# A change to a kernel

A Trainium2 kernel in raw Bass. Each change is traced through the code before it is run; then its result is given, and at the end why.

## The kernel

This version passes the check below. Parts that the changes do not touch are left out, as marked.

~~~python
from contextlib import ExitStack
import numpy as np
import concourse.bass as bass
from concourse import mybir
F32 = mybir.dt.float32
I32 = mybir.dt.int32
BF16 = mybir.dt.bfloat16
U32 = mybir.dt.uint32
U16 = mybir.dt.uint16
ALU = mybir.AluOpType
ACT = mybir.ActivationFunctionType
AX = mybir.AxisListType
P = 128
# ... lines 14 to 16 left out
        self.sem, self.unit, self.credit = sem, unit, credit
    def at(self, count):
        return count * self.unit + self.credit * self.unit
    def again(self, total):
        return Signal(self.sem, self.unit, self.credit + total)
def build(nc, L0_attn_x, L0_attn_W_pe, L0_attn_b_pe, L0_attn_stt_energy, L0_attn_W_fc, L0_attn_gamma,
# ... lines 23 to 26 left out
    NB, L, D = L0_attn_x.shape
    T = NB * L
    NT = T // P
    TPB = L // P
# ... lines 31 to 33 left out
    HG = 4
# ... lines 35 to 39 left out
    with ExitStack() as ctx:
        def sb(name, *shape, dt=F32):
            return ctx.enter_context(nc.sbuf_tensor(name, list(shape), dt))
        def signal(name, unit=1, credit=0):
# ... lines 44 to 50 left out
        X = sb("X", P, NT, D)
# ... lines 52 to 77 left out
        def view(at, *shape, dt=None):
            n = int(np.prod(shape))
            v = arena[:, at:at + n]
            if dt is not None:
                v = v.bitcast(dt)
            if len(shape) == 1:
                return v
            names = "abcdef"[:len(shape)]
            return v.rearrange(f"p ({' '.join(names)}) -> p {' '.join(names)}",
                               **{n: s for n, s in zip(names[1:], shape[1:])})
# ... lines 88 to 104 left out
        BL = 32
        NBL = L // BL
        WIN = 2 * BL
        GW = NBL * WIN
        FIRST_TAP = BL - PAD
        assert KP == BL and HG * BL == P and HD * HG == BL and FIRST_TAP >= 0
# ... lines 111 to 138 left out
        assert o + 4 * 9 * P <= 30000, o + 4 * 9 * P
        TURN, DYN, GATE, FCB, ACC = 0, (1, 4), (2, 5), 3, (6, 7)
        WQB = (1, 2, 4)
        band_dram = nc.dram_tensor("band_scratch", (NB * NG * P * GW,), F32, kind="Internal").ap()
# ... lines 143 to 197 left out
        assert o4 + 6 * QN <= 30000
# ... lines 199 to 236 left out
        NE = L1_ffn_W1.shape[0]
        VN = view(2 * T // P * D, NT, D + NE)
        VN_END = 2 * T // P * D + NT * (D + NE)
        SQ = view(VN_END, NT, 2 * D)
        o5 = VN_END + 2 * T // P * D
# ... lines 242 to 259 left out
        assert o5 <= 30000, o5
# ... lines 261 to 270 left out
        k_dram = nc.dram_tensor("k_scratch", (NB, P, L), F32, kind="Internal").ap()
        kT_dram = nc.dram_tensor("kT_scratch", (NB, D, L), F32, kind="Internal").ap()
        qT_dram = nc.dram_tensor("qT_scratch", (NB, D, L), F32, kind="Internal").ap()
# ... lines 274 to 298 left out
        GRAD_SCALE = 2.0 / (T * D)
# ... lines 300 to 313 left out
        assert 4 * L + 12 * HID <= 2 * T // P * D
# ... lines 315 to 335 left out
        assert o7 <= 30000, o7
# ... lines 337 to 364 left out
        TOPK = 2
        ROUTE_PREFIX = 15
        CAP = -(-(12 * T * TOPK) // (10 * NE))
        FCH = FF // P
        CT = -(-CAP // P)
# ... lines 370 to 376 left out
        NEK = TOPK * NE
# ... lines 378 to 380 left out
        before = sb("before", P, P)
        REGION = NE * CAP
        ROWS = TOPK * REGION
        RW = D + 3
        FR, ZR = 19, 15
        fill = view(25500, FR, RW)
        zeros = view(25500 + FR * RW, ZR * RW)
        assert o7 <= 25500
        XR = view(17000, NT, RW)
        o9 = 17000 + NT * RW
        RS, CS, PS = 7, 12, 5
        GL = view(o9, TPB, NE)
        o9 += TPB * NE
        NA = TOPK * NT
# ... lines 395 to 398 left out
        gs = view(o9, 13, TPB)
        ge = view(o9 + 13 * TPB, 3, TPB, NE)
        o9 += 13 * TPB + 3 * TPB * NE
        gk = view(o9, 4, TPB, NEK)
        gr = view(o9 + 4 * TPB * NEK, NEK)
        gp = view(o9 + 4 * TPB * NEK + NEK, TPB, TOPK)
        o9 += 4 * TPB * NEK + NEK + TPB * TOPK
        ROW = view(o9, 12, NT)
        g_stats = view(o9 + 12 * NT, TPB, 6)
        o9 += 12 * NT + TPB * 6
        assert o9 <= 30000
        run = sb("run", P, NEK)
        second_at = sb("second_at", P, NE * CT)
        minus_half = sb("minus_half", P, TPB)
        powers = sb("powers", P, 3, TPB)
        gates_apart = signal("gates_apart")
        put_at = sb("put_at", P, NA, dt=U32)
        buf_dram = nc.dram_tensor("expert_in_scratch", (ROWS, RW), F32, kind="Internal").ap()
        rt = {"raw": xT5_mm.again(NB), "lx": xT5_ready.again(NB), "logits": res_ready.again(NB), "apart": logits_shifted,
              "gated": e_exp.again(NB * NG + NT), "step": fp4_step.again(9 + 4 * NB), "prefix_mm": wqT_mm.again(2),
# ... lines 419 to 429 stand in the diff
        filled = band_in[2].again(HG * NB)
        scattered = signal("scattered", 16)
        o10 = 0
        W1_l = view(o10, 2, FF)
        W2_l = view(o10 + 2 * FF, 2, FCH, D)
        o10 += 4 * FF
        bn_l = view(o10, 2, CT, RW)
        o10 += 2 * CT * RW
        b2_l = view(o10, 2, CT, RW)
        o10 += 2 * CT * RW
        y_at = view(o10, 2, CT, dt=U32)
        o10 += 2 * CT
        y_part, y_gate = view(o10, 2, CT), view(o10 + 2 * CT, 2, CT)
        o10 += 4 * CT
        bT = view(o10, CT * P)
        o10 += CT * P
        hE = view(o10, FCH, CT * P)
        o10 += FCH * CT * P
# ... lines 448 to 455 stand in the diff
        b1_s = sb("b1_s", P, 2, FCH)
# ... lines 457 to 462 stand in the diff
        ex = {"b1s": rt["lx"].again(3), "b1_mm": wfcT_mm.again(1), "b1": silu_ready.again(NT), "tr": hqT_mm.again(NT), "bT": hqT_ready.again(NT),
              "h_mm": qkv_mm.again(NT), "gelu": sig_ready.again(NB * NG), "y_mm": down_tile.again(NT), "y": v_biased.again(NT)}
        row_split = ex["tr"].again(3)
        w_load = [kT_saved[s].again(NB // 2) for s in range(2)]
        PIECES = [(4 * q, min(4 * q + 4, CT)) for q in range(3)]
        bn_load = [qT_saved[s].again(NB // 2) for s in range(2)]
        yo_put = [signal(f"yo_put{s}", 16) for s in range(3)]
        YO_BASE, ISSUED = (1, 1, 0), (TPB, TPB, CT - 2 * TPB)
        at_ready = qk_biased.again(NT)
        at_summed = sum_sq_ready.again(NB)
        merged = k_ready
        YO_FIRST = 1
# ... lines 475 to 480 stand in the diff
            body(1, 1)
            with engine.Fori(0, 3) as i:
                for c in range(2, 10):
                    body(8 * i + c, c)
            for n in range(26, NT):
                body(n, n)
        def layernorm_stats(src, n0, n1):
            for n in range(n0, n1):
                nc.vector.bn_stats(stats[:, n, :], src[:, n, :]).then_inc(ln["stats"].sem, ln["stats"].unit)
        CHAIN_OF = {0: 1, 1: 2}
        STEPS_BEFORE = {0: 0, 1: 11}
        lot_steps = [22]
        LOTS = [(0, 24), (0, 16), (24, 32), (16, 32), (0, 24), (24, 32)]
        GN_FIRST, LN_FIRST, GN_LAST, LN_LAST, LN3_FIRST, LN3_LAST = range(6)
        assert NT == 32 and NB == 8
        def layernorm_ve(dve, r, eps, n0=0, n1=NT):
            dve.wait_ge(ln["stats"].sem, ln["stats"].at(n1))
            base = STEPS_BEFORE[r]
            mean_e, m2_e, mean_o, m2_o = (stats[:, n0:n1, f] for f in (1, 2, 4, 5))
            t0, t1, t2, t3, mu, v_e = (t[:, n0:n1] for t in (rs0, rs1, rs2, rs3, mean, ve))
# ... lines 501 to 649 left out
        assert TPB == 4
# ... lines 651 to 717 left out
        XB = X[:].rearrange("p (b c) d -> p b (c d)", b=NB)
        XNB = XN[:].rearrange("p (b c) d -> p b (c d)", b=NB)
        @block.sync
        def _(sp):
            x_v = L0_attn_x.rearrange("b (p c) d -> p b (c d)", c=TPB)
            for (lo, hi), landed in zip(X_PARTS, (x_first, x_in[0], x_in[1])):
                sp.dma_start(XB[:, lo:hi, :], x_v[:, lo:hi, :]).then_inc(landed.sem, landed.unit)
# ... lines 725 to 754 left out
            def band_load(b, g):
# ... lines 756 to 758 left out
                for j in range(HG):
                    at = j * BL * GW
                    rows_ = band_rows(b, g)[at:at + BL * (GW - 1)].rearrange("(p x) -> p x", p=BL)
                    skewed = bass.AP(rows_.tensor, rows_.offset, [[GW - 1, BL], [1, GW]])
                    sp.dma_start(landed_w[j * BL:(j + 1) * BL, g, :], skewed).then_inc(band_in[g].sem, band_in[g].unit)
            for b in range(NB):
                for g in range(NG):
                    band_save(b, g)
                    if g:
                        band_load(b, g - 1)
                band_load(b, NG - 1)
            def save(dram, staged, ready, saved, g):
                sp.wait_ge(ready.sem, ready.at(g + 1))
                sp.dma_start(dram[g:g + 1].rearrange("g p t -> (g p) t"), staged[:, g % 2, :]).then_inc(saved[g % 2].sem, saved[g % 2].unit)
            def fill_rows():
                sp.wait_ge(fill_made.sem, fill_made.at(4))
                n_filled = 0
                for r0 in range(0, REGION // (P * ZR) * P * ZR, P * ZR):
                    sp.dma_start(buf_dram[r0:r0 + P * ZR, :].rearrange("(p r) w -> p (r w)", p=P), zeros[:, 0:ZR * RW]).then_inc(filled.sem, filled.unit)
                    n_filled += 1
                rest = REGION % (P * ZR)
                sp.dma_start(buf_dram[REGION - rest:REGION, :].rearrange("(p r) w -> p (r w)", r=2), zeros[0:rest // 2, 0:2 * RW]).then_inc(filled.sem, filled.unit)
                n_filled += 1
                for r0 in range(REGION, REGION + REGION // (P * FR) * P * FR, P * FR):
                    sp.dma_start(buf_dram[r0:r0 + P * FR, :].rearrange("(p r) w -> p (r w)", p=P), fill.rearrange("p r w -> p (r w)")).then_inc(filled.sem, filled.unit)
# ... lines 784 to 790 stand in the diff
                    sp.dma_start(kT_l[:, s, :], kT_dram[bass.ds(g, 1)].rearrange("g p t -> (g p) t")).then_inc(k_load[s].sem, k_load[s].unit)
                    sp.wait_ge(tt["gV"].sem, tt["gV"].at(r * NT + (g - 1) * TPB))
                    sp.dma_start(k_l[:, s].rearrange("p c d -> p (c d)"), k_dram[bass.ds(g, 1)].rearrange("g p t -> (g p) t")).then_inc(k_load[s].sem, k_load[s].unit)
                if r:
                    for g in range(NB):
                        load_k(g, g % 2)
                        if g == 1:
                            fill_rows()
                else:
                    def saved_k(g):
                        sp.wait_ge(kT_saved[g % 2].sem, kT_saved[g % 2].at(g // 2 + 1))
                        sp.wait_ge(k_saved[g % 2].sem, k_saved[g % 2].at(g // 2 + 1))
                        load_k(g, g % 2)
                    for g in range(NB + 1):
                        if g < NB:
                            save(kT_dram, kTs, kT_ready, kT_saved, g)
                            save(qT_dram, qTs, qT_ready, qT_saved, g)
                        if g:
                            save(k_dram, kBs, kB_ready, k_saved, g - 1)
                        if g == 4:
                            sp.wait_ge(kqT_mm.sem, kqT_mm.at(4))
                            saved_k(0)
                            saved_k(1)
                    for g in range(2, NB):
                        saved_k(g)
                    for s in range(2):
                        sp.wait_ge(qT_saved[s].sem, qT_saved[s].at(NB // 2))
            sp.wait_ge(tt["gV"].sem, tt["gV"].at(STEPS * NT))
            def load_q(g, s):
                sp.wait_ge(f_ab.sem, f_ab.at((g - 1) * HC))
# ... lines 821 to 827 stand in the diff
                load_q(g, g % 2)
            sp.wait_ge(f_hr.sem, f_hr.at(NB * HC))
            sp.wait_ge(f_o.sem, f_o.at(NB))
            def load_w(e, s):
                sp.wait_ge(ex["y_mm"].sem, ex["y_mm"].at((e - 1) * 3))
                sp.dma_start(W1_l[:, s:s + 1, :], L1_ffn_W1[bass.ds(e, 1)].rearrange("e d f -> d e f")).then_inc(w_load[s].sem, w_load[s].unit)
                sp.dma_start(W2_l[:, s], L1_ffn_W2[bass.ds(e, 1)].rearrange("e (c p) d -> p (e c) d", p=P)).then_inc(w_load[s].sem, w_load[s].unit)
            def load_rows(e, s):
                sp.wait_ge(at_ready.sem, at_ready.at(e - 1))
                sp.sem_inc(waited.sem, 1)
                sp.wait_ge(merged.sem, merged.at(e - 1))
                sp.sem_inc(waited.sem, 1)
                full = (CT - 1) * P
                for k, dst in ((0, bn_l), (1, b2_l)):
                    rows = buf_dram[bass.ds(e * CAP + k * REGION, CAP), :]
                    sp.dma_start(dst[:, s, 0:CT - 1, :], rows[0:full, :].rearrange("(c p) d -> p c d", p=P)).then_inc(bn_load[s].sem, bn_load[s].unit)
                    sp.dma_start(dst[0:CL, s, CT - 1, :], rows[full:CAP, :]).then_inc(bn_load[s].sem, bn_load[s].unit)
            def turn_rows(e):
                sp.wait_ge(row_split.sem, row_split.at(3 * e))
                sp.sem_inc(waited.sem, 1)
                for q, (c0, c1) in enumerate(PIECES):
                    sp.dma_start_transpose(rowT_halves[:, c0 * P:c1 * P].bitcast(U16).rearrange("p (b t) -> p b t", t=P),
                                           row_halves[:, c0 * P:c1 * P].bitcast(U16)).then_inc(row_turned[q].sem, row_turned[q].unit)
            load_w(0, 0)
            load_w(1, 1)
            sp.wait_ge(scattered.sem, scattered.at(NA))
            for q, (c0, c1) in enumerate(PIECES):
                for k, dst in ((0, bn_l), (1, b2_l)):
                    rows = buf_dram[k * REGION:k * REGION + CAP, :]
                    whole = min(c1, CT - 1)
                    sp.dma_start(dst[:, 0, c0:whole, :], rows[c0 * P:whole * P, :].rearrange("(c p) d -> p c d", p=P)).then_inc(piece_in[q].sem, piece_in[q].unit)
                    if c1 == CT:
                        sp.dma_start(dst[0:CL, 0, CT - 1, :], rows[(CT - 1) * P:CAP, :]).then_inc(piece_in[q].sem, piece_in[q].unit)
            load_rows(1, 1)
            turn_rows(1)
            with sp.Fori(0, NE // 2 - 1) as i:
                for s in range(2):
                    load_rows(2 * i + s + 2, s)
                    load_w(2 * i + s + 2, s)
                    turn_rows(2 * i + s + 2)
            BQ = NB // NQ
# ... lines 869 to 880 stand in the diff
        @block.gpsimd
        def _(pool):
            pool.iota(inv_count[:], [[1, L]], base=1, channel_multiplier=0, allow_small_or_imprecise_dtypes=True).then_inc(made.sem, made.unit)
            pool.memset(head_rows[:], 0.0).then_inc(zeroed.sem, zeroed.unit)
            pool.memset(ident[:], 0.0).then_inc(made.sem, made.unit)
            pool.memset(own_head[:], 1.0).then_inc(made.sem, made.unit)
            pool.memset(ones[:], 1.0).then_inc(made.sem, made.unit)
            for w in (w_dyn, w_gate):
                pool.memset(w[:].rearrange("p g (j k) -> p (g j) k", k=KP)[:, :, K:], 0.0)
            pool.wait_ge(made.sem, made.at(3))
            pool.affine_select(out=ident[:], in_=ident[:], compare_op=ALU.not_equal, fill=1.0, base=0,
                                        pattern=[[-1, P]], channel_multiplier=1).then_inc(made2.sem, made2.unit)
            pool.affine_select(out=own_head[:], in_=own_head[:], compare_op=ALU.is_ge, fill=0.0, base=0,
                                        pattern=[[-HD, H]], channel_multiplier=1).then_inc(made2.sem, made2.unit)
            pool.wait_ge(made2.sem, made2.at(2))
            pool.affine_select(out=own_head[:], in_=own_head[:], compare_op=ALU.is_ge, fill=0.0, base=HD - 1,
                                        pattern=[[HD, H]], channel_multiplier=-1).then_inc(made2.sem, made2.unit)
            for q in range(8):
                pool.memset(ci_diag.rearrange("p s g i j d -> p (s g i j d)")[:, q * L:(q + 1) * L], 0.0).then_inc(conv_zero.sem, conv_zero.unit)
            pool.memset(least_scale[:], -(2.0 ** 22) * 1e-12)
# ... lines 901 to 927 left out
            pool.iota(place_base[:, NE:], [[CAP, NE]], base=REGION + CAP - 1, channel_multiplier=0, allow_small_or_imprecise_dtypes=True).then_inc(rt_made.sem, rt_made.unit)
# ... lines 929 to 934 left out
            pool.dma_start(w_proj[:, 0:D], L1_attn_proj_w).then_inc(yo_put[0].sem, yo_put[0].unit)
            pool.dma_start(b_proj[:], L1_attn_proj_b.partition_broadcast(P)).then_inc(yo_put[1].sem, yo_put[1].unit)
# ... lines 937 to 1049 left out
            def between_tiles(r, n):
                if r == 0:
                    if n == 26:
                        pool.memset(fill[:, 0:10, :], 0.0).then_inc(fill_made.sem, fill_made.unit)
                    elif n == 27:
                        pool.memset(fill[:, 10:FR, :], 0.0).then_inc(fill_made.sem, fill_made.unit)
                    elif n == 28:
                        pool.wait_ge(fill_made.sem, fill_made.at(2))
                        pool.iota(fill[:, :, D], [[0, FR]], base=T, channel_multiplier=0, allow_small_or_imprecise_dtypes=True).then_inc(fill_made.sem, fill_made.unit)
# ... lines 1059 to 1064 left out
            for r in range(STEPS):
# ... lines 1066 to 1078 left out
                if r == 0:
                    pool.wait_ge(shift_ready.sem, shift_ready.at(3 + LN3_LAST))
                    pool.wait_ge(v_biased.sem, v_biased.at(NT))
                    pool.wait_ge(yo_put[1].sem, yo_put[1].at(YO_FIRST))
# ... lines 1083 to 1091 left out
            pool.iota(XR[:, :, D], [[L, NB], [1, TPB]], base=0, channel_multiplier=TPB, allow_small_or_imprecise_dtypes=True).then_inc(ns["ident"].sem, ns["ident"].unit)
            pool.wait_ge(ns["ident"].sem, ns["ident"].at(2))
            def scatter(a):
                pool.indirect_dma_start(
                    out=buf_dram, out_offset=bass.IndirectOffsetOnAxis(ap=put_at[:, a:a + 1], axis=0),
                    in_=XR[:, a // TOPK, :], in_offset=None, bounds_check=last_row, oob_is_err=False).then_inc(scattered.sem, scattered.unit)
            pool.wait_ge(filled.sem, filled.at(N_FILLED))
            GA = TPB * TOPK
            last_row = pool.to_reg(ROWS - 1)
            for g in range(1, NB + 2):
                if g <= NB:
                    pool.wait_ge(rt["ve"].sem, rt["ve"].at(g))
                    pool.tensor_tensor(out=powers[:, 2, :], in0=powers[:, 0, :], in1=powers[:, 1, :], op=ALU.pow).then_inc(rt["inv"].sem, rt["inv"].unit)
                if g >= 2:
                    pool.wait_ge(rt["gated"].sem, rt["gated"].at(g - 1))
                    pool.wait_ge(rt["xn"].sem, rt["xn"].at(g - 1))
                    pool.wait_ge(rt["put"].sem, rt["put"].at(g - 1))
                    for a in range((g - 2) * GA, (g - 1) * GA):
                        scatter(a)
            last_pair = pool.to_reg(TOPK * T - 1)
# ... lines 1112 to 1118 stand in the diff
                    pool.indirect_dma_start(
                        out=to, out_offset=bass.IndirectOffsetOnAxis(ap=y_at[0:r, s, j:j + 1], axis=0),
                        in_=yo[0:r, q, j % 4, :], in_offset=None, bounds_check=bound, oob_is_err=False).then_inc(yo_put[q].sem, yo_put[q].unit)
        @block.scalar
        def _(act):
            by_head = bass.AP(L0_attn_W_pe.tensor, L0_attn_W_pe.offset, [[0, H], [2 * K, HD], [1, 2 * K]])
            act.dma_start(w_pe[:], by_head).then_inc(first_in.sem, first_in.unit)
            act.dma_start(w_fc[:], L0_attn_W_fc).then_inc(wfc_in.sem, wfc_in.unit)
            layernorm_root(act, 0, 0, FIRST_TILES)
            act.wait_ge(shift_ready.sem, shift_ready.at(1))
            def normalised(b):
                if not 0 <= b < NB:
                    return
                if b == FIRST_TILES // TPB:
                    act.wait_ge(shift_ready.sem, shift_ready.at(2))
                for n in range(b * TPB, (b + 1) * TPB):
                    nc.scalar.activation(XN[:, n, :], X[:, n, :], ACT.Identity, bias=shift[:, n:n + 1], scale=rstd[:, n:n + 1]).then_inc(ln["out"].sem, ln["out"].unit)
            def gate(b, g):
                if not 0 <= b < NB:
                    return
# ... lines 1139 to 1165 left out
            def diagonal(b):
# ... lines 1167 to 1173 left out
                for j in range(HG):
                    rows_ = slice(j * BL, (j + 1) * BL)
                    ins = nc.scalar.activation(ci_diag[rows_, b % 2, :, :, j, :], ci_rows[rows_, :].rearrange("p (i g d) -> p g i d", i=NBL, g=NG), ACT.Copy)
# ... lines 1177 to 1260 left out
            def summed_down(g):
                act.wait_ge(down_tile.sem, down_tile.at((g + 1) * TPB))
                nc.scalar.activation(XB[:, g, :], bank[DOWN][:], ACT.Copy).then_inc(x2_ready.sem, x2_ready.unit)
# ... lines 1264 to 1438 left out
                    scaled_tokens(g - 1)
            def scaled_rows(e, s, q):
                act.wait_ge(ex["y"].sem, ex["y"].at(3 * e + q + 1))
                for j in range(4 * q, min(4 * q + 4, CT)):
                    r = P if j < CT - 1 else CL
                    nc.scalar.activation(yo[0:r, q, j % 4, :], yo[0:r, q, j % 4, :], ACT.Copy, scale=y_gate[0:r, s, j:j + 1]).then_inc(y_scaled.sem, y_scaled.unit)
            act.wait_ge(ex["b1"].sem, ex["b1"].at(1))
            def expert(e, s):
                act.wait_ge(ex["y_mm"].sem, ex["y_mm"].at(e * 3))
                act.wait_ge(ex["b1s"].sem, ex["b1s"].at(e + 1))
                for z, (q, c) in enumerate(ROW_ORDER):
                    at, w = QS[q]
                    act.wait_ge(ex["h_mm"].sem, ex["h_mm"].at(e * FCH * 3 + z + 1))
                    nc.scalar.activation(hE[:, c, at:at + w], bank[2 + z % 3][:, 0:w], ACT.Gelu_apprx_tanh,
                                         bias=b1_s[:, s, c:c + 1]).then_inc(ex["gelu"].sem, ex["gelu"].unit)
                    if (q, c) == Y0_AFTER:
                        scaled_rows(e, s, 0)
                for q in (1, 2):
                    scaled_rows(e, s, q)
            for e in range(NE):
# ... lines 1459 to 1465 stand in the diff
            pe.wait_ge(made2.sem, made2.at(1))
            pe.wait_ge(made.sem, made.at(4))
            def turn(b):
                if not 0 <= b < NB:
                    return
                pe.wait_ge(ln["out"].sem, ln["out"].at((b + 1) * TPB))
                if b:
                    pe.wait_ge(scanned.sem, scanned.at(b))
                for j in range(TPB):
                    m = nc.tensor.transpose(bank[TURN][:].rearrange("d (p j) -> d j p", j=TPB)[:, j, :], XN[:, b * TPB + j, :], ident[:])
                m.then_inc(turned.sem, turned.unit)
            def energy_parts(b, g):
                if not 0 <= b < NB:
                    return
                n = NG * b + g
                pe.wait_ge(averaged.sem, averaged.at(b + 1))
                if n >= 2:
                    pe.wait_ge(sig_ready.sem, sig_ready.at(n - 1))
                    pe.wait_ge(dyn_ready.sem, dyn_ready.at(n - 1))
                nc.tensor.matmul(bank[DYN[g % 2]][:], w_dyn[:, g, :], ciT[:, b % 2, :], start=True, stop=True)
                nc.tensor.matmul(bank[GATE[g % 2]][:], w_gate[:, g, :], ciT[:, b % 2, :], start=True, stop=True).then_inc(gates.sem, gates.unit)
            def convolve(b, g):
# ... lines 1488 to 1494 left out
                rows_ = slice(g * BL, (g + 1) * BL)
                for z, i in enumerate([*range(0, NBL, 2), *range(1, NBL, 2)]):
                    t0, t1 = i * BL, min((i + 2) * BL, L)
                    m = nc.tensor.matmul(bank[ACC[b % 2]][rows_, t0:t1], ci_diag[:, b % 2, g, i].rearrange("p j d -> p (j d)"),
# ... lines 1499 to 1620 left out
            def turn_kq(g):
                pe.wait_ge(unit_ready.sem, unit_ready.at(g + 1))
                for part, (at_, to, done) in enumerate(((D, 6, kT_ready), (0, 7, qT_ready))):
                    if g:
                        pe.wait_ge(done.sem, done.at(g))
                    for j in range(TPB):
                        m = nc.tensor.transpose(bank[to][:, j * P:(j + 1) * P], QK[:, g * TPB + j, at_:at_ + D], ident[:])
# ... lines 1628 to 1654 left out
            for r in range(STEPS):
# ... lines 1656 to 1772 left out
                if r == 0:
                    for i in range(2):
                        pe.wait_ge(yo_put[i].sem, yo_put[i].at(YO_FIRST))
# ... lines 1776 to 1802 left out
            def projection_weights():
                pe.wait_ge(ns["upd"].sem, ns["upd"].at(3 * STEPS))
                pe.wait_ge(yo_put[0].sem, yo_put[0].at(YO_FIRST))
# ... lines 1806 to 1863 left out
            def expert(e, i, s, last=False):
                pe.wait_ge(w_load[s].sem, w_load[s].at(2 * (i + 1)))
                for z, (q, c) in enumerate(ROW_ORDER):
                    at, w = QS[q]
                    if c == 0:
                        pe.wait_ge(ex["bT"].sem, ex["bT"].at(3 * e + q + 1))
                    pe.wait_ge(ex["gelu"].sem, ex["gelu"].at(e * FCH * 3 + z + 1 - 3))
                    mm(bank[2 + z % 3][:, 0:w], W1_l[:, s, c * P:(c + 1) * P], bT[:, at:at + w]).then_inc(ex["h_mm"].sem, ex["h_mm"].unit)
                    if (q, c) == Y0_AFTER:
                        pe.wait_ge(ex["gelu"].sem, ex["gelu"].at(e * FCH * 3 + FCH))
                        out_rows(e, s, 0)
                    if (q, c) == (2, 0) and last:
                        pe.wait_ge(ex["gelu"].sem, ex["gelu"].at(e * FCH * 3 + 2 * FCH))
                        out_rows(e, s, 1)
                for q in (2,) if last else (1, 2):
                    pe.wait_ge(ex["gelu"].sem, ex["gelu"].at(e * FCH * 3 + (q + 1) * FCH))
                    out_rows(e, s, q)
# ... lines 1881 to 1888 left out
            with pe.Fori(0, NE // 2 - 1) as i:
                for s in range(2):
                    expert(2 * i + s, i, s)
            expert(NE - 2, NE // 2 - 1, 0)
            expert(NE - 1, NE // 2 - 1, 1, last=True)
            pe.wait_ge(ex["bT"].sem, ex["bT"].at(3 * NE))
        @block.vector
        def _(dve):
# ... lines 1897 to 2000 left out
            def first_sum(b):
                dve.wait_ge(xbeta_ready.sem, xbeta_ready.at(b + 1))
                dve.wait_ge(gamma_applied.sem, gamma_applied.at(b + 1))
                nc.vector.tensor_tensor(XB[:, b, :], XNB[:, b, :], XB[:, b, :], ALU.add).then_inc(x1_ready.sem, x1_ready.unit)
# ... lines 2005 to 2234 left out
            def moments(g):
                base = RS * g
                dve.wait_ge(f_o.sem, f_o.at(g + 1))
                tiles = slice(g * TPB, (g + 1) * TPB)
                TT(X[:, tiles, :], quarter[:, :, 0:D], X[:, tiles, :], ALU.add).then_inc(x3_ready.sem, x3_ready.unit)
                if g == 0:
                    dve.wait_ge(rt["lx"].sem, rt["lx"].at(3))
                TT(GL, quarter[:, :, D:D + NE], router_x[:, tiles, :], ALU.add).then_inc(rt["raw"].sem, rt["raw"].unit)
# ... lines 2243 to 2273 left out
            def choices(g):
                tiles, cs, base = slice(g * TPB, (g + 1) * TPB), rt["choice"], CS * g
                lg, best, pr2 = LG[:, tiles, :], ROW[:, 0, tiles], ge[:, 2]
# ... lines 2277 to 2291 left out
                TT(OHK[:, tiles, 0:NE], ge[:, 1], wide(gs[:, 10, :], TPB), ALU.is_equal).then_inc(cs.sem, cs.unit)
                dve.wait_ge(cs.sem, cs.at(base + 6))
                v.scalar_tensor_tensor(out=pr2, in0=OHK[:, tiles, 0:NE], scalar=-1e30, in1=lg, op0=ALU.mult, op1=ALU.add).then_inc(cs.sem, cs.unit)
# ... lines 2295 to 2306 left out
                TT(OHK[:, tiles, NE:], ge[:, 1], wide(gs[:, 11, :], TPB), ALU.is_equal).then_inc(cs.sem, cs.unit)
                dve.wait_ge(cs.sem, cs.at(base + 12))
                v.tensor_reduce(gr, OHK[:, tiles, :].rearrange("p c e -> p e c"), AX.X, ALU.add).then_inc(rt["index"].sem, rt["index"].unit)
            def gates_of(g):
                tiles = slice(g * TPB, (g + 1) * TPB)
                dve.wait_ge(gates_apart.sem, gates_apart.at(g + 1))
                v.tensor_scalar(XR[:, tiles, D + 1], XR[:, tiles, D + 2], -0.5, 0.5, ALU.mult, ALU.add).then_inc(rt["gated"].sem, rt["gated"].unit)
# ... lines 2314 to 2321 left out
            def places(g):
                tiles, ps, base = slice(g * TPB, (g + 1) * TPB), rt["place"], PS * g
                oh = OHK[:, tiles, :]
# ... lines 2325 to 2334 left out
                v.tensor_copy(put_at[:, g * TPB * TOPK:(g + 1) * TPB * TOPK], gp.rearrange("p c k -> p (c k)")).then_inc(rt["put"].sem, rt["put"].unit)
# ... lines 2336 to 2344 left out
                        if c == 1 and g >= 2:
                            positions_read(g - 2)
                            places(g - 2)
                            gates_of(g - 2)
                        if c == 3 and g:
                            normalise_tokens(g - 1)
                        dve.wait_ge(f_sr.sem, f_sr.at(z + 1))
                        if c == 0:
                            dve.wait_ge(f_o.sem, f_o.at(g + 1 - 2))
                        TT(f_h[:, s, c, :], f_s[:, z % FRING, :], bank[2 * (z % FRING) + 1][:], ALU.mult).then_inc(f_hr.sem, f_hr.unit)
                else:
                    positions_read(g - 2)
                    places(g - 2)
                    gates_of(g - 2)
                    if g == NB:
                        normalise_tokens(g - 1)
                if 1 <= g <= NB:
                    choices(g - 1)
            step = rs.again(RS * NB)
            dve.wait_ge(rt["counted"].sem, rt["counted"].at(1))
# ... lines 2365 to 2370 stand in the diff
                    r = P if j < CT - 1 else CL
                    ins = v.scalar_tensor_tensor(out=bn_l[0:r, s, j, :], in0=b2_l[0:r, s, j, :], scalar=second_at[0:r, bass.ds(e * CT + j, 1)],
                                                 in1=bn_l[0:r, s, j, :], op0=ALU.mult, op1=ALU.add)
                ins.then_inc(merged.sem, merged.unit)
                dve.wait_ge(merged.sem, merged.at(e + 1))
            def halves(x, c0, c1):
                return x[:, c0 * P:c1 * P].bitcast(U16).rearrange("p (u k) -> p u k", u=2)
            def split_rows(s, q):
                c0, c1 = PIECES[q]
                v.tensor_copy(halves(row_halves, c0, c1).rearrange("p u (c d) -> p u c d", d=D),
                              bn_l[:, s, c0:c1, 0:D].bitcast(U16).rearrange("p c (d u) -> p u c d", u=2)).then_inc(row_split.sem, row_split.unit)
            def rows_ready(e, q):
                c0, c1 = PIECES[q]
                dve.wait_ge(row_turned[q].sem, row_turned[q].at(e))
                dve.wait_ge(ex["h_mm"].sem, ex["h_mm"].at((e - 1) * FCH * 3 + (q + 1) * FCH))
                v.tensor_copy(bT[:, c0 * P:c1 * P].bitcast(U16).rearrange("p (k u) -> p u k", u=2),
                              halves(rowT_halves, c0, c1)).then_inc(ex["bT"].sem, ex["bT"].unit)
            def bias_ready(e, s):
                v.tensor_copy(b1_s[:, s, :], b1_T[:, bass.ds(e * FCH, FCH)]).then_inc(ex["b1s"].sem, ex["b1s"].unit)
            def biased(e, s, q):
                dve.wait_ge(ex["y_mm"].sem, ex["y_mm"].at(3 * e + q + 1))
                dve.wait_ge(yo_put[q].sem, yo_put[q].at(YO_BASE[q] + ISSUED[q] * e))
                if q < 2:
                    TT(yo[:, q], bank[5 + q][:].rearrange("p (c d) -> p c d", d=D),
                                  b2_b[:, bass.ds(e, 1), :].to_broadcast([P, TPB, D]), ALU.add).then_inc(ex["y"].sem, ex["y"].unit)
# ... lines 2396 to 2406 stand in the diff
                    v.scalar_tensor_tensor(out=y_at[:, s, full], in0=second_at[:, bass.ds(e * CT, CT - 1)], scalar=float(T),
                                           in1=bn_l[:, s, full, D], op0=ALU.mult, op1=ALU.add)
                    v.scalar_tensor_tensor(out=y_at[0:CL, s, rest], in0=second_at[0:CL, bass.ds(e * CT + CT - 1, 1)], scalar=float(T),
                                           in1=bn_l[0:CL, s, rest, D], op0=ALU.mult, op1=ALU.add)
                dve.wait_ge(at_summed.sem, at_summed.at(e + 1))
                TT(y_gate[:, s, full], y_part[:, s, full], bn_l[:, s, full, D + 1], ALU.add)
                TT(y_gate[0:CL, s, rest], y_part[0:CL, s, rest], bn_l[0:CL, s, rest, D + 1], ALU.add).then_inc(at_ready.sem, at_ready.unit)
                dve.wait_ge(at_ready.sem, at_ready.at(e + 1))
                biased(e, s, 0)
                if not last:
# ... lines 2417 to 2427 stand in the diff
                        split_rows(s, q)
            dve.wait_ge(ex["b1"].sem, ex["b1"].at(1))
            def merge_piece(q):
                c0, c1 = PIECES[q]
                dve.wait_ge(piece_in[q].sem, piece_in[q].at(4 if c1 == CT else 2))
                for j in range(c0, c1):
                    r = P if j < CT - 1 else CL
                    ins = v.scalar_tensor_tensor(out=bn_l[0:r, 0, j, :], in0=b2_l[0:r, 0, j, :], scalar=second_at[0:r, j:j + 1],
                                                 in1=bn_l[0:r, 0, j, :], op0=ALU.mult, op1=ALU.add)
                ins.then_inc(piece_merged.sem, piece_merged.unit)
            def piece_ready(q):
                w = (PIECES[q][1] - PIECES[q][0]) * P if q < 2 else P + CL
                dve.wait_ge(ex["tr"].sem, ex["tr"].at(q + 1))
                v.tensor_copy(bT[:, q * 512:q * 512 + w], bank[q % 2][:, 0:w]).then_inc(ex["bT"].sem, ex["bT"].unit)
            merge_piece(0)
            merge_piece(1)
            v.tensor_copy(b1_s[:, 0, :], b1_T[:, 0:FCH]).then_inc(ex["b1s"].sem, ex["b1s"].unit)
            piece_ready(0)
            merge_piece(2)
            piece_ready(1)
            piece_ready(2)
            dve.wait_ge(piece_merged.sem, piece_merged.at(3))
            v.memset(y_part[:, 0, :], 0.0).then_inc(merged.sem, merged.unit)
            dve.wait_ge(merged.sem, merged.at(1))
            merge(1, 1, 4)
            for q in range(3):
                split_rows(1, q)
# ... lines 2455 to 2472 stand in the diff
        'L1_attn_qn_scale', 'L1_attn_qn_bias', 'L1_attn_kn_scale', 'L1_attn_kn_bias', 'L1_attn_ttt_gate',
        'L1_attn_ttt_val', 'L1_attn_ttt_proj', 'L1_attn_proj_w', 'L1_attn_proj_b', 'L1_ffn_Wg', 'L1_ffn_bg',
        'L1_ffn_W1', 'L1_ffn_b1', 'L1_ffn_W2', 'L1_ffn_b2']
_OUTS = [((8, 512, 128), 'float32')]
def kernel(**inputs):
    import numpy as _np
    import concourse.bacc as _bacc
    from concourse import mybir as _mybir
    from concourse.bass_utils import run_bass_kernel_spmd as _run
    nc = _bacc.Bacc("TRN2", target_bir_lowering=False, num_devices=1)
    arrays, args = {}, []
    for name in _INS:
        a = _np.ascontiguousarray(inputs[name])
        arrays[f"in_{name}_dram"] = a
        args.append(nc.dram_tensor(f"in_{name}_dram", a.shape, _mybir.dt.from_np(a.dtype), kind="ExternalInput").ap())
    for i, (shape, dtype) in enumerate(_OUTS):
        dt = _mybir.dt.from_np(_np.dtype(dtype))
        args.append(nc.dram_tensor(f"out_{i}_dram", shape, dt, kind="ExternalOutput").ap())
    build(nc, *args)
    r = _run(nc, [arrays], core_ids=[0])
    got = tuple(r.results[0][f"out_{i}_dram"] for i in range(len(_OUTS)))
    return got[0]
~~~

## The check

Each version is built for the chip and then run in the instruction-level simulator with its race detector on. The run must end, and the outputs must be finite and agree with the reference within bounds. A version can fail by a data race, a semaphore race, a deadlock, NaN or inf, wrong values, a read of memory that it has not written, or a refusal by the build. The simulator fills memory that was never written with NaN and refuses most reads of bytes that still belong to an earlier tile.

## Change 1, to the kernel above

~~~diff
--- before.py
+++ after.py
@@ -419,11 +419,13 @@
               "choice": x_level.again(2 * NB), "place": nrm_step.again(7 * NB), "scale": unit_ready.again(NB),
               "index": wq_ready.again(5), "ve": ln["ve"].again(8), "inv": ln["std"].again(8),
               "xn": ln["out"].again(3 * NT), "put": q_scaled, "counted": q_ready}
-        N_FILLED = 6 + REGION // (P * FR) + 1 + 3
+        N_FILLED = 6 + REGION // (P * FR) + 1 + 4
         pair_dram = nc.dram_tensor("pair_rows_scratch", (TOPK * T, D), F32, kind="Internal").ap()
         last_dram = nc.dram_tensor("last_rows_scratch", (T, D), F32, kind="Internal").ap()
+        seventh_dram = nc.dram_tensor("seventh_rows_scratch", (T, D), F32, kind="Internal").ap()
         pair_rows = view(17000, TOPK, NB, TPB * D)
-        last_rows = view(17000 + TOPK * NB * TPB * D, NB, TPB * D)
+        last_rows = pair_rows[:, 0]
+        seventh_rows = view(17000 + TOPK * NB * TPB * D, NB, TPB * D)
         assert 17000 + (TOPK + 1) * NB * TPB * D <= 30000
         fill_made = signal("fill_made")
         rt_made = signal("rt_made")
@@ -448,8 +450,9 @@
         yo = view(o10, 3, TPB, D)
         o10 += 3 * TPB * D
         assert o10 <= 17000, o10
-        row_halves = view(22000, CT * P)
-        rowT_halves = view(22000 + CT * P, CT * P)
+        row_halves = view(o10, CT * P)
+        assert o10 + CT * P <= 17000
+        rowT_halves = view(17000 + TOPK * NB * TPB * D, CT * P)
         row_turned = [k_load[0].again(NB * STEPS), k_load[1].again(NB * STEPS), q_load[0].again(NB // 2)]
         b1_n = sb("b1_n", NE * FCH, P)
         b1_T = sb("b1_T", P, NE * FCH)
@@ -457,6 +460,7 @@
         b2_b = sb("b2_b", P, NE, D)
         NQ = 4
         pair_in = [band_saved[q].again(NB) for q in range(NQ)]
+        N_SUMS = TOPK * NQ + NQ
         last_in = [x_in[0].again(1), x_in[1].again(1), band_in[3].again(HG * NB), first_in.again(N_FIRST),
                    *(row_turned[q].again(NE - 1) for q in range(3)), q_load[1].again(NB // 2)]
         x_summed = x1_ready.again(NB)
@@ -475,6 +479,7 @@
         Y0_AFTER = (1, 0)
         y_scaled = scanned.again(NB)
         piece_in = [x_first.again(1), band_in[0].again(HG * NB), band_in[1].again(HG * NB)]
+        seventh_in = [piece_in[0].again(2), piece_in[1].again(2), piece_in[2].again(4), filled.again(N_FILLED)]
         piece_merged = diag_ready.again(NB)
         def by_tiles(engine, body):
             body(0, 0)
@@ -784,7 +789,7 @@
                     n_filled += 1
                 rest = REGION % (P * FR)
                 sp.dma_start(buf_dram[ROWS - rest:, :], fill[0:rest, 0, :]).then_inc(filled.sem, filled.unit)
-                assert rest <= P and n_filled + 1 + 3 == N_FILLED
+                assert rest <= P and n_filled + 1 + 4 == N_FILLED
             for r in range(STEPS):
                 def load_k(g, s):
                     sp.wait_ge(tt["b"].sem, tt["b"].at(r * NT + (g - 1) * TPB))
@@ -821,7 +826,7 @@
                 sp.dma_start(qT_l[:, s, :], qT_dram[bass.ds(g, 1)].rearrange("g p t -> (g p) t")).then_inc(q_load[s].sem, q_load[s].unit)
             load_q(0, 0)
             load_q(1, 1)
-            for rows_ in (pair_dram[0:T], pair_dram[T:2 * T], last_dram):
+            for rows_ in (pair_dram[0:T], pair_dram[T:2 * T], seventh_dram, last_dram):
                 sp.dma_start(rows_.rearrange("(p r) d -> p (r d)", p=P).rearrange("p (a k) -> p a k", k=1024),
                              zeros[:, 0:1024].unsqueeze(1).to_broadcast([P, T // P * D // 1024, 1024])).then_inc(filled.sem, filled.unit)
             for g in range(2, NB):
@@ -869,12 +874,18 @@
             pair_v = pair_dram.rearrange("(k b p c) d -> k p b (c d)", k=TOPK, b=NB, c=TPB)
             last_v = last_dram.rearrange("(b p c) d -> p b (c d)", b=NB, c=TPB)
             for q in range(3):
-                sp.wait_ge(yo_put[q].sem, yo_put[q].at(YO_BASE[q] + ISSUED[q] * (NE - 1)))
+                sp.wait_ge(yo_put[q].sem, yo_put[q].at(YO_BASE[q] + ISSUED[q] * (NE - 2)))
             for q in range(NQ):
                 for k in range(TOPK):
                     sp.dma_start(pair_rows[:, k, q * BQ:(q + 1) * BQ, :], pair_v[k, :, q * BQ:(q + 1) * BQ, :]).then_inc(pair_in[q].sem, pair_in[q].unit)
+            seventh_v = seventh_dram.rearrange("(b p c) d -> p b (c d)", b=NB, c=TPB)
+            for q in range(3):
+                sp.wait_ge(yo_put[q].sem, yo_put[q].at(YO_BASE[q] + ISSUED[q] * (NE - 1)))
+            for q in range(NQ):
+                sp.dma_start(seventh_rows[:, q * BQ:(q + 1) * BQ, :], seventh_v[:, q * BQ:(q + 1) * BQ, :]).then_inc(seventh_in[q].sem, seventh_in[q].unit)
             for q in range(3):
                 sp.wait_ge(yo_put[q].sem, yo_put[q].at(YO_BASE[q] + ISSUED[q] * NE))
+            sp.wait_ge(x_summed.sem, x_summed.at(TOPK * NQ))
             for b in range(NB):
                 sp.dma_start(last_rows[:, b, :], last_v[:, b, :]).then_inc(last_in[b].sem, last_in[b].unit)
             sp.wait_ge(stored.sem, stored.at(NB))
@@ -1112,7 +1123,10 @@
             last_token = pool.to_reg(T - 1)
             for e in range(NE):
                 s = e % 2
-                to, bound = (pair_dram, last_pair) if e < NE - 1 else (last_dram, last_token)
+                if e < NE - 2:
+                    to, bound = pair_dram, last_pair
+                else:
+                    to, bound = seventh_dram if e == NE - 2 else last_dram, last_token
                 for j in range(CT):
                     q, r = j // 4, P if j < CT - 1 else CL
                     pool.wait_ge(y_scaled.sem, y_scaled.at(CT * e + j + 1))
@@ -1459,7 +1473,7 @@
                 expert(e, e % 2)
             o_v = out.rearrange("b (p c) d -> p b (c d)", c=TPB)
             for b in range(NB):
-                act.wait_ge(x_summed.sem, x_summed.at(TOPK * NQ + b + 1))
+                act.wait_ge(x_summed.sem, x_summed.at(N_SUMS + b + 1))
                 act.dma_start(o_v[:, b, :], XB[:, b, :]).then_inc(stored.sem, stored.unit)
         @block.tensor
         def _(pe):
@@ -2365,6 +2379,13 @@
             over = second_at[:].rearrange("p (e c) -> p e c", c=CT)
             TT(over, slot_at[:].unsqueeze(1).to_broadcast([P, NE, CT]), bank[7][:, 0:NE].unsqueeze(2).to_broadcast([P, NE, CT]), ALU.is_ge).then_inc(step.sem, step.unit)
             dve.wait_ge(step.sem, step.at(1))
+            BQ = NB // NQ
+            def pairs_added(q):
+                tiles = slice(q * BQ, (q + 1) * BQ)
+                dve.wait_ge(pair_in[q].sem, pair_in[q].at(TOPK))
+                TT(XB[:, tiles, :], XB[:, tiles, :], pair_rows[:, 0, tiles, :], ALU.add).then_inc(x_summed.sem, x_summed.unit)
+                dve.wait_ge(x_summed.sem, x_summed.at(TOPK * q + 1))
+                TT(XB[:, tiles, :], XB[:, tiles, :], pair_rows[:, 1, tiles, :], ALU.add).then_inc(x_summed.sem, x_summed.unit)
             def merge(e, s, loads):
                 dve.wait_ge(bn_load[s].sem, bn_load[s].at(loads))
                 for j in range(CT):
@@ -2396,11 +2417,11 @@
                 else:
                     TT(yo[:, q, 0:1, :], bank[5 + q][:, 0:D].unsqueeze(1), b2_b[:, bass.ds(e, 1), :], ALU.add)
                     TT(yo[0:CL, q, 1:2, :], bank[5 + q][0:CL, D:2 * D].unsqueeze(1), b2_b[0:CL, bass.ds(e, 1), :], ALU.add).then_inc(ex["y"].sem, ex["y"].unit)
-            def expert(e, i, s, further=True, last=False):
+            def expert(e, i, s, further=True, own=False, last=False):
                 full, rest = slice(0, CT - 1), slice(CT - 1, CT)
                 TT(y_part[:, s, full], bn_l[:, s, full, D + 2], second_at[:, bass.ds(e * CT, CT - 1)], ALU.mult)
                 TT(y_part[0:CL, s, rest], bn_l[0:CL, s, rest, D + 2], second_at[0:CL, bass.ds(e * CT + CT - 1, 1)], ALU.mult).then_inc(at_summed.sem, at_summed.unit)
-                if last:
+                if own:
                     v.tensor_copy(y_at[:, s, full], bn_l[:, s, full, D])
                     v.tensor_copy(y_at[0:CL, s, rest], bn_l[0:CL, s, rest, D])
                 else:
@@ -2417,11 +2438,16 @@
                     rows_ready(e + 1, 0)
                     rows_ready(e + 1, 1)
                     bias_ready(e + 1, 1 - s)
+                if last:
+                    pairs_added(0)
+                    pairs_added(1)
                 if further:
                     merge(e + 2, s, 4 * (i + 1 + s))
                 biased(e, s, 1)
                 if not last:
                     rows_ready(e + 1, 2)
+                else:
+                    pairs_added(2)
                 biased(e, s, 2)
                 if further:
                     for q in range(3):
@@ -2455,18 +2481,17 @@
             with dve.Fori(0, NE // 2 - 1) as i:
                 for s in range(2):
                     expert(2 * i + s, i, s)
-            expert(NE - 2, NE // 2 - 1, 0, further=False)
-            expert(NE - 1, NE // 2 - 1, 1, further=False, last=True)
-            BQ = NB // NQ
+            expert(NE - 2, NE // 2 - 1, 0, further=False, own=True)
+            expert(NE - 1, NE // 2 - 1, 1, further=False, own=True, last=True)
+            pairs_added(3)
             for q in range(NQ):
                 tiles = slice(q * BQ, (q + 1) * BQ)
-                dve.wait_ge(pair_in[q].sem, pair_in[q].at(TOPK))
-                TT(XB[:, tiles, :], XB[:, tiles, :], pair_rows[:, 0, tiles, :], ALU.add).then_inc(x_summed.sem, x_summed.unit)
-                dve.wait_ge(x_summed.sem, x_summed.at(TOPK * q + 1))
-                TT(XB[:, tiles, :], XB[:, tiles, :], pair_rows[:, 1, tiles, :], ALU.add).then_inc(x_summed.sem, x_summed.unit)
+                dve.wait_ge(seventh_in[q].sem, seventh_in[q].at(1))
+                dve.wait_ge(x_summed.sem, x_summed.at(TOPK * NQ))
+                TT(XB[:, tiles, :], XB[:, tiles, :], seventh_rows[:, tiles, :], ALU.add).then_inc(x_summed.sem, x_summed.unit)
             for b in range(NB):
                 dve.wait_ge(last_in[b].sem, last_in[b].at(1))
-                dve.wait_ge(x_summed.sem, x_summed.at(TOPK * NQ))
+                dve.wait_ge(x_summed.sem, x_summed.at(N_SUMS))
                 TT(XB[:, b, :], XB[:, b, :], last_rows[:, b, :], ALU.add).then_inc(x_summed.sem, x_summed.unit)
 _INS = ['L0_attn_x', 'L0_attn_W_pe', 'L0_attn_b_pe', 'L0_attn_stt_energy', 'L0_attn_W_fc', 'L0_attn_gamma',
         'L0_attn_beta', 'L0_ffn_w_gate', 'L0_ffn_w_up', 'L0_ffn_w_down', 'L1_attn_qkv_w', 'L1_attn_qkv_b',
~~~

### Trace

1. The diff, hunk by hunk.
- `N_FILLED` ends in `+ 4`. `seventh_dram` is new, `last_rows` becomes `pair_rows[:, 0]`, and `seventh_rows` takes the old `last_rows` bytes.
- `row_halves` moves to `view(o10, CT * P)` and `rowT_halves` to `17000 + TOPK * NB * TPB * D`.
- `N_SUMS` and `seventh_in` are new. The latter reuses the `piece_in` and `filled` semaphores.
- The assert on `n_filled` and the zero-fill loop gain one DMA.
- SP's tail loads pairs at `NE - 2`, `seventh_rows` at `NE - 1`, and `last_rows` at `NE` plus `x_summed` at 8.
- Pool's scatter target becomes three-way.
- Act's store waits on `N_SUMS + b + 1`.
- DVE gains `pairs_added(q)` and an `own` flag on `expert`. Pair sums 0 to 2 run inside the last expert and sum 3 after it. A seventh-sum loop is new.

2. Sizes. `NB`=8, `NT`=32, `TPB`=4, L=512, D=128, T=4096. The name "seventh" and `NE - 2` point to NE=8. Then CAP=ceil(98304/80)=1229, CT=10, CL=77, RW=131, REGION=9832. CT=10 agrees with `P + CL` in `piece_ready(2)`.
In words of the arena, `pair_rows` is 17000 to 25192 and `seventh_rows` 25192 to 29288, under 30000. `last_rows` is 17000 to 21096. `rowT_halves` is 25192 to 26472.

3. Does `row_halves` fit? FF is not printed. With FF=512, `o10` is 2048+5240+20+40+1280+5120+1536=15284, and 15284+1280=16564. The new assert demands at most 17000, so this fits; the printed lines do not give FF itself.

4. Is `row_halves` legal as the source of `dma_start_transpose`? The Trainium skill's DMA page lists 32-byte SBUF alignment among the transpose constraints. The terms 4*FF, 5240, 1280, the `hE` words and 1536 are all multiples of 8 words, but 20+40=60 words is 240 bytes, so the start lies 16 bytes past a 32-byte line relative to the arena. The old 22000 words lay on such a line.
The destination `rowT_halves` starts at byte 100768 = 32*3149, which is aligned. The skill's table does not say whether the row means the source, the destination or both, nor that the builder tests it. The arena's own base is not printed. This stays open as a possible refusal.

5. Who owns the bytes of `row_halves` before? The first write is `split_rows(1, q)`, after `merge(1, 1, 4)`. By then DVE has finished `moments`, which waits `f_o` for every group, and `load_w` already overwrites the low arena after `f_hr` and `f_o`. The router views printed lie from 17000 up. The views left out cannot be seen.

6. Does `rowT_halves` meet `fill` (25500 to 27989)? Yes, in bytes. SP issues `turn_rows(1)` after `scattered.at(NA)`. Pool's scatters come after `pool.wait_ge(filled.sem, filled.at(N_FILLED))`, so every DMA that reads `fill` or `zeros` has landed. That wait closes it.

7. The fill count: zeros 9832//1920=5 plus 1 gives 6; `fill` gives 9832//2432=4 plus 1; then 4 zero-fills of pair halves, seventh and last. The total is 15, and `N_FILLED` is 6+4+1+4=15. Every row of `seventh_dram` is zeroed before any scatter.

8. `pair_rows` is now loaded while experts 6 and 7 run. Could live bytes be overwritten? In 17000 to 25192 stood, among others, `XR` (scatter sources, finished under `scattered.at(NA)`), the router views (last used before the experts) and the old halves, now moved away. Expert buffers other than `rowT_halves`, which starts at 25192, end by 17000. Nothing printed there is live.

9. `seventh_rows` covers `rowT_halves`, whose last use is `rows_ready(7, q)`. On DVE in `expert(6)`, `rows_ready(7, 2)` stands before `biased(6, 0, 2)`. The load waits `yo_put[2]` at `ISSUED*7`, which needs `biased(6, ., 2)`, Act's scaling and Pool's scatter. VectorE is strict FIFO by the skill, and the copy precedes the instruction that raises `ex["y"]`. The transposes themselves landed before `rows_ready` passed `row_turned`. So the overwrite is ordered.

10. Can the wait at `ISSUED * (NE - 2)` be met early by expert 6's scatters? `biased(6, 0, q)` itself waits `YO_BASE[q] + ISSUED[q] * 6` before writing `yo`, so none of expert 6's scatters on that semaphore is issued until experts 0 to 5 are complete. The count is exact, and likewise at 7 and 8.

11. Pair contents. Experts 0 to 5 write `pair_dram` rows second*T+token. Experts 6 and 7 with `own` write the token alone, to `seventh_dram` and `last_dram` with bound T-1. Pool's `e < NE - 2` agrees with DVE's `own=True` for NE-2 and NE-1. An empty slot merges to token T: 2T exceeds 2T-1 and T exceeds T-1, so both are dropped. A token's two choices are different experts, so no row repeats. Rows not written are zero.

12. `y_at[:, 0]` for expert 6 is rewritten by `tensor_copy`; the readers were expert 4's scatters. `biased(5, ., q)` for all q waited `ISSUED*5`, covering experts 0 to 4, earlier on DVE. The copies come before the `at_ready` increment and its wait, as on the other branch.

13. Semaphores of `seventh_in`. `piece_in[0]` and `[1]` take 2 DMAs each, `[2]` takes 4, and `filled` 15, matching `.again(2), .again(2), .again(4), .again(N_FILLED)`. All were waited in full by DVE or Pool before any expert output. `last_in` uses `x_in`, `band_in[3]`, `first_in`, `row_turned` and `q_load[1]`; none is shared with it.

14. `x_summed` by hand: `pairs_added(0)` makes 1, waits 1, makes 2; q=2 waits 5; q=3 waits 7 and ends at 8. The seventh loop waits 8 and makes 9 to 12 = `N_SUMS`. The last loop waits 12 and makes 13 to 20. Act waits 13 to 20.

15. Is there a cycle? SP's pair loads need only experts 0 to 5. DVE in expert 7 waits on those loads, which SP issued without needing expert 7. SP then waits yo_put for expert 6, next for expert 7, next `x_summed` 8; DVE reaches 8 after `pairs_added(3)` with no SP step beyond the pair loads. The last transposes `turn_rows(7)` are issued before the tail. No cycle.

16. `last_rows` over `pair_rows[:, 0]`: SP's `sp.wait_ge(x_summed.sem, x_summed.at(TOPK * NQ))` follows every read of the pairs. The seventh adds touch other bytes. The XB adds are plain fp32 SBUF operands on VectorE.

17. Weighing. The riskiest new access is the `seventh_rows` load over `rowT_halves`, closed by the `yo_put` wait at `NE - 1`. What remains is the transpose source's 16-byte offset, a possible refusal that no printed line confirms. The forecast is that the version passes.

Verdict before the run: it passes the check (chance of passing: 82 in 100).

### Result

The version passed the check.

## Why change 1 passed

A near version failed with a semaphore race:

~~~text
SemaphoreRace: DVE (I-11479) waits for semaphore $135 band_saved0 >= 160, which can be met by SP (I-644) (incremented it to 144), SP (I-645) (incremented it to 160) and also by SP (I-645) (incremented it to 160), SP (I-655) (incremented it to 176): on hardware the wait may pass after either.
~~~

From that version to this one:

~~~diff
--- before.py
+++ after.py
@@ -461,5 +461,4 @@
         NQ = 4
         pair_in = [band_saved[q].again(NB) for q in range(NQ)]
-        seventh_in = [pair_in[q].again(TOPK) for q in range(NQ)]
         N_SUMS = TOPK * NQ + NQ
         last_in = [x_in[0].again(1), x_in[1].again(1), band_in[3].again(HG * NB), first_in.again(N_FIRST),
@@ -481,4 +480,5 @@
         y_scaled = scanned.again(NB)
         piece_in = [x_first.again(1), band_in[0].again(HG * NB), band_in[1].again(HG * NB)]
+        seventh_in = [piece_in[0].again(2), piece_in[1].again(2), piece_in[2].again(4), filled.again(N_FILLED)]
         piece_merged = diag_ready.again(NB)
         def by_tiles(engine, body):
~~~

The easiest break was the completion count of the new `seventh_rows` loads. SP issues them after `yo_put` reaches `ISSUED[q] * (NE - 1)`, which may come before DVE, inside its last expert, has passed `pair_in[q].at(TOPK)`. Nothing orders a seventh load behind that wait or behind the completion of the pair loads.

The near version put both on one semaphore: `pair_in[q].again(TOPK)`. On `band_saved0`, eight band saves make 128, the two pair loads make 144 and 160, and the first seventh load makes 176. The message names exactly this: the wait for 160 can be met by I-644 and I-645, or by I-645 and I-655. I-655 is likely the q = 0 seventh load, and the wait is likely that of `pairs_added(0)`. In the second case one pair row block may not have landed when it is added.

The message says that the wait may pass after either pair, and the Trainium skill's DMA page gives the reason: loads from one issuing engine need not complete in issue order, so a wait meant for an earlier DMA can be met by a later one in flight on the same semaphore.

The passing line is `seventh_in = [piece_in[0].again(2), piece_in[1].again(2), piece_in[2].again(4), filled.again(N_FILLED)]`. DVE's `merge_piece` and Pool's `N_FILLED` wait had already consumed every earlier increment there, before any expert's output let SP pass `yo_put`.

The trace in hindsight. The forecast was right. Step 13 decided it: the earlier increments 2, 2, 4 and 15 recount, and each was waited for in full before the seventh loads. Step 17 ranked the overwrite of `rowT_halves` as riskiest instead; step 9 closes that.

The pass settles step 4's doubt for build and simulator: the transpose source 16 bytes past a 32-byte line (relative to the arena) was accepted, if FF is a multiple of 128. On a chip that is not run. It also settles step 3's fit, which rested on a guessed FF of 512, and step 5's bytes under left-out views. NE = 8 in step 2 was inferred from a name.

To carry over. When a change adds a DMA whose completion reuses an existing semaphore, check that every wait on that semaphore's earlier increments is passed, or that the increments it counts have all landed, before the new DMA can be issued; being later on the same issuing engine does not order their completions.
